# A change to a kernel

A Trainium2 kernel in raw Bass. Each change is traced through the code before it is run; then its result is given, and at the end why.

## The inputs

The reference program's inputs, by name, type and shape:

~~~text
x: float32 [16, 128, 256]
ctx_1024: float32 [16, 128, 256]
mask_Bx1xS2_ik1: int32 [16, 1, 128]
L0_ffn_in_proj_w: float32 [4, 768, 256]
L0_ffn_in_proj_b: float32 [4, 768]
L0_ffn_out_proj_w: float32 [4, 256, 256]
L0_ffn_out_proj_b: float32 [4, 256]
L0_ffn_ln1_w: float32 [4, 256]
L0_ffn_ln1_b: float32 [4, 256]
L0_ffn_lin1_w: float32 [4, 1024, 256]
L0_ffn_lin1_b: float32 [4, 1024]
L0_ffn_lin2_w: float32 [4, 256, 1024]
L0_ffn_lin2_b: float32 [4, 256]
L0_ffn_ln2_w: float32 [4, 256]
L0_ffn_ln2_b: float32 [4, 256]
L0_ffn_gate_w: float32 [4, 256]
L0_ffn_gate_b: float32 [4]
L1_xattn_Wq: float32 [256, 256]
L1_xattn_bq: float32 [256]
L1_xattn_Wk: float32 [256, 256]
L1_xattn_bk: float32 [256]
L1_xattn_Wv: float32 [256, 256]
L1_xattn_bv: float32 [256]
L1_xattn_Wo: float32 [256, 256]
L1_xattn_bo: float32 [256]
L1_ffn_index_b: int32 [512]
L1_ffn_index_t: int32 [512]
L1_ffn_sw1: float32 [128, 256]
L1_ffn_sb1: float32 [128]
L1_ffn_sw2: float32 [128, 256]
L1_ffn_sb2: float32 [128]
L1_ffn_sw3: float32 [256, 128]
L1_ffn_sb3: float32 [256]
L1_ffn_s_ln_g: float32 [128]
L1_ffn_s_ln_b: float32 [128]
L1_ffn_sg_w: float32 [1, 256]
L1_ffn_sg_b: float32 [1]
L1_ffn_eg_w: float32 [8, 256]
L1_ffn_eg_b: float32 [8]
L1_ffn_exp_bias: float32 [8]
L1_ffn_ew1: float32 [8, 128, 256]
L1_ffn_eb1: float32 [8, 128]
L1_ffn_ew2: float32 [8, 128, 256]
L1_ffn_eb2: float32 [8, 128]
L1_ffn_ew3: float32 [8, 256, 128]
L1_ffn_eb3: float32 [8, 256]
L1_ffn_sel_ln_g: float32 [128]
L1_ffn_sel_ln_b: float32 [128]
~~~

## The kernel

This version passes the check below. Parts that the changes do not touch are left out, as marked.

~~~python
import concourse.bass as bass
from concourse import mybir
from contextlib import ExitStack
B, S, D = 16, 128, 256
KC = D // 128
H, HD = 16, 16
E, TOPK = 4, 2
DFF = 1024
FC = DFF // 128
EM, HM, M = 8, 128, 512
MT = M // 128
UNITS = B * TOPK
# ... lines 13 to 17 left out
W_QKV, W_OUT, W_L1, W_L2 = 0, KC * 3 * D, KC * 4 * D, KC * 4 * D + KC * DFF
W_EXP = W_L2 + FC * D
W_ALL = E * W_EXP
# ... lines 21 to 32 left out
R_STAGE, R_TVEC, R_COMB = 0, 2 * TCH + 160, 2304
# ... lines 34 to 39 left out
B_QK = DFF
B_ALL = DFF + 2 * D
def encoder_kernel(nc, x_d, ctx_d, mask_d, w_d, wc_d, vec_d, vc_d, b1_d, gw_d, gb_d, tw_d, tvec_d, tg_d, tb_d,
# ... lines 43 to 47 left out
    ds = bass.ds
    stack = ExitStack()
    with stack:
        def sb(name, shape, dt=f32):
            return stack.enter_context(nc.sbuf_tensor(name, shape, dt))
        ps = stack.enter_context(nc.psum_tensor("ps", [128, 8, 512], f32))
        x = sb("x", [128, B * D])
        w_hi = sb("w_hi", [128, W_ALL], bf16)
        w_lo = sb("w_lo", [128, W_ALL], bf16)
        vec = sb("vec", [128, V_ALL])
        b1hl = sb("b1hl", [128, B_ALL], bf16)
# ... lines 59 to 91 left out
        xh = sb("xh", [128, KC, 128], bf16)
        xl = sb("xl", [128, KC, 128], bf16)
        h = sb("h", [128, DFF])
        hh = sb("hh", [128, FC, 128], bf16)
        hl = sb("hl", [128, FC, 128], bf16)
# ... lines 97 to 115 left out
        comb = vec[:, R_COMB:R_COMB + MT * 3 * D]
        rows = w_lo[:, W_ALL - 16 * M:].bitcast(f32).rearrange("p (k m) -> p k m", m=M)
# ... lines 118 to 121 left out
        def sem(name):
            return stack.enter_context(nc.semaphore(name))
        (x_in0, x_in1, x_in2, ctx_in00, ctx_in01, ctx_in10, ctx_in11, cst_in, kst_in, mask_in, w_in0, w_in1, vec_in, b1_in, gw_in, wc_in, vc_in,
         tvec_in) = (sem(n) for n in (
# ... lines 126 to 128 left out
        cst_ready, ones_ready, vones_ready, b1_zero, b1_hi, b1_ready, w_hi_ready, w_lo_ready, wc_hi_ready, wc_ready = (
            sem(n) for n in ("cst_ready", "ones_ready", "vones_ready", "b1_zero", "b1_hi", "b1_ready", "w_hi_ready",
                             "w_lo_ready", "wc_hi_ready", "wc_ready"))
        (a_stats, a_var, a_veps, a_rstd, a_q, a_T, a_hi, a_split, a_s, a_m01, a_neg, a_sm, a_sn, a_max, a_bias,
         a_p, a_pT, a_pTs, a_pv, a_rsum, a_keep, a_x, a_gstats, a_gvar, a_gveps, a_grstd, a_g, a_gm, a_gmean) = (
            sem("a_" + n) for n in ("stats", "var", "veps", "rstd", "q", "T", "hi", "split", "s", "m01", "neg", "sm",
                                    "sn", "max", "bias", "p", "pT", "pTs", "pv", "rsum", "keep", "x", "gstats", "gvar",
                                    "gveps", "grstd", "g", "gm", "gmean"))
        g_prod, g_log, g_fill, g_dve, g_exp, g_ready = (
            sem("g_" + n) for n in ("prod", "log", "fill", "dve", "exp", "ready"))
        (y_stats, y_var, y_veps, y_rstd, y_ready, yT_psum, yT_hi, yT_ready) = (
            sem("y_" + n) for n in ("stats", "var", "veps", "rstd", "ready", "T_psum", "T_hi", "T_ready"))
        (qk_psum, v_psum, v_sb, qkT_hi, qk_split, s_psum, m_max, m_hi, m_split, mT_psum, mT_sb, st_psum,
         pT_a, pT_b, oT_psum, oT_sb, o_row, o_rsum, o_sb, oo_psum, oo_hi, oo_split, proj_psum, ybo_ready) = (
            sem(n) for n in ("qk_psum", "v_psum", "v_sb", "qkT_hi", "qk_split", "s_psum", "m_max", "m_hi",
                             "m_split", "mT_psum", "mT_sb", "st_psum", "pT_a", "pT_b", "oT_psum", "oT_sb", "o_row",
                             "o_rsum", "o_sb", "oo_psum", "oo_hi", "oo_split", "proj_psum", "ybo_ready"))
        (res1, l1_stats, l1_var, l1_veps, l1_rstd, l1_xn, l1_g, x1_ready, x1b_ready) = (
            sem(n) for n in ("res1", "l1_stats", "l1_var", "l1_veps", "l1_rstd", "l1_xn", "l1_g", "x1_ready",
                             "x1b_ready"))
        (x1T_psum, x1T_hi, x1T_split, h_a, h_b, h_sb_a, h_sb_b, hT_a, hT_b, hh_a, hh_b, hl_a, hl_b, ff_psum,
         res2, l2_stats, l2_var, l2_veps, l2_rstd, l2_xn, l2_g, y2_ready, x_acc) = (
            sem(n) for n in ("x1T_psum", "x1T_hi", "x1T_split", "h_a", "h_b", "h_sb_a", "h_sb_b", "hT_a", "hT_b",
                             "hh_a", "hh_b", "hl_a", "hl_b", "ff_psum", "res2", "l2_stats", "l2_var", "l2_veps",
                             "l2_rstd", "l2_xn", "l2_g", "y2_ready", "x_acc"))
        c_ctx, tw_in0, tw_in1, tw_hi, tw_lo, s_comb, s_shared, s_out = (
            sem("c_" + n) for n in ("ctx", "tw_in0", "tw_in1", "tw_hi", "tw_lo", "comb", "shared", "out"))
        s_stats, s_var, s_veps, s_rstd, s_y, s_yT, s_yhi, s_ysplit, s_h, s_hb, s_e, s_e1, s_r, s_a = (
            l1_stats, l1_var, l1_veps, l1_rstd, l1_xn, x1T_psum, x1T_hi, x1T_split, h_a, h_sb_a, h_b, h_sb_b, l1_g, hT_a)
        s_g, s_gst, s_gvar, s_gveps, s_grs, s_gn, s_gg, s_z, s_zT, s_zhi, s_zsplit, s_o, s_sh, s_sum = (
            hT_b, l2_stats, l2_var, l2_veps, l2_rstd, l2_xn, l2_g, y2_ready, hh_b, hh_a, hl_a, ff_psum, res2, x1_ready)
        tg_in, tb_in, idx_in, row_in, tg_hi, tg_split, d_gidx, d_sidx, d_idx, d_gather, d_gshared, d_chain, d_out = (
            sem("d_" + n) for n in ("tg_in", "tb_in", "idx_in", "row_in", "tg_hi", "tg_split", "gidx", "sidx", "idx", "gather", "gshared",
                                    "chain", "out"))
        d_xT, d_xhi, d_xsplit, d_gl, d_gb, d_ge, d_sel, d_diff, d_we, d_oT, d_oTs = (
            a_T, a_hi, a_split, a_s, a_bias, a_p, a_max, a_keep, a_pTs, a_pT, a_m01)
        d_bc, d_ohb, d_xm, d_h, d_e, d_var, d_veps, d_rstd, d_gn, d_gg, d_z, d_zT, d_zhi, d_zsplit, d_zm, d_o, d_fin = (
            a_pv, a_neg, a_gm, a_x, a_rsum, a_var, a_veps, a_rstd, a_q, a_g, a_sm, a_sn, a_gstats, a_gvar, a_grstd,
            a_gmean, a_gveps)
        C1, D1 = UNITS + 1, B + 1
        tg = sb("tg", [128, KC, EM + 1])
        tg_h = sb("tg_h", [128, KC, EM + 1], bf16)
        tg_l = sb("tg_l", [128, KC, EM + 1], bf16)
        tb = v[0:EM, :, :].rearrange("p h k -> p (h k)")
        ids = sb("ids", [128, 10, MT])
        gidx = sb("gidx", [128, MT], i32)
        sidx = sb("sidx", [128, MT], i32)
        dg = stage[:, 0, 0:9 * MT * (EM + 1)].rearrange("p (k t e) -> p k t e", k=9, t=MT)
        dsm = sb("dsm", [128, 8, MT])
        de = y2
        ohT = h[0:EM, 512:512 + M]
        ohTb = o[0:EM, :].bitcast(bf16)
        free = T_ALL
        ohb = w_hi[:, free:free + MT * EM * 128].rearrange("p (t e k) -> p t e k", t=MT, k=128)
        free += MT * EM * 128
        xm = w_hi[:, free:free + 2 * EM * 2 * KC * 128].rearrange("p (a e c k) -> p a e c k", a=2, e=EM, k=128)
        free += 2 * EM * 2 * KC * 128
        zm = w_hi[:, free:free + 2 * EM * 2 * 128].rearrange("p (a e c k) -> p a e c k", a=2, e=EM, k=128)
        xT = w_lo[:, T_ALL:T_ALL + MT * 2 * KC * 128].rearrange("p (t c k) -> p t c k", t=MT, k=128)
        zT = w_lo[:, T_ALL + 2048:T_ALL + 2560].rearrange("p (a c k) -> p a c k", a=2, k=128)
# ... lines 189 to 202 left out
        yca_hi, yca_lo = (ycT_hi, hh), (ycT_lo, hl)
        block = stack.enter_context(nc.Block())
        @block.sync
        def _(sp):
# ... lines 207 to 225 left out
            def bias_rows(e):
                sp.dma_start(vec[:, ds(e * V_EXP, V_EXP)],
                             vec_d[:, ds(e * V_EXP, V_EXP)].broadcast_to([128, V_EXP])).then_inc(vec_in, 16)
            def next_of_pair(i, parity, with_ctx):
                for j in range(2):
                    sp.wait_ge(w_lo_ready, i * 2 + (j + 1))
                    sp.dma_start(stage[:, j, :], w_d[:, ds(i * (2 * WCH) + (2 + j) * WCH, WCH)]).then_inc(
                        w_in1 if j else w_in0, 16)
                    if with_ctx:
                        sp.wait_ge(a_x, i * 2 + (j + 1))
                        sp.dma_start(ctx_a[parity][j], ctx_d[:, ds(i * (2 * D) + (4 + j) * D, D)]).then_inc(
# ... lines 237 to 249 left out
            sp.dma_start(ctxc[:, :], ctx_d[:, 0:D]).then_inc(c_ctx, 16)
            sp.wait_ge(yT_psum, B + 1)
            sp.dma_start(ctxc[:, :], ctx_d[:, D:2 * D]).then_inc(c_ctx, 16)
            sp.wait_ge(yT_psum, B + 2)
            sp.dma_start(ctxc[:, :], ctx_d[:, 2 * D:3 * D]).then_inc(c_ctx, 16)
            sp.wait_ge(y2_ready, UNITS)
            sp.dma_start(tstage[:, 0, :], tw_d[:, 0:TCH]).then_inc(tw_in0, 16)
            sp.dma_start(tstage[:, 1, :], tw_d[:, TCH:2 * TCH]).then_inc(tw_in1, 16)
# ... lines 258 to 262 left out
            def next_weights(c, j):
                sp.wait_ge(tw_lo, c - 1)
                sp.dma_start(tstage[:, j, :], tw_d[:, ds(c * TCH, TCH)]).then_inc(tw_in1 if j else tw_in0, 16)
            def next_context(b):
                sp.wait_ge(yT_psum, b + B)
                sp.dma_start(ctxc[:, :], ctx_d[:, ds(b * D, D)]).then_inc(c_ctx, 16)
            def put_tokens(b):
                sp.wait_ge(s_y, b + C1)
                sp.dma_start(comb_d[ds(b * S, S), 0:D], x[:, ds(b * D, D)]).then_inc(s_comb, 16)
                sp.dma_start(comb_d[ds(b * S, S), D:2 * D], t1[:, :]).then_inc(s_comb, 16)
            def put_shared(b):
                sp.wait_ge(s_sum, b + C1)
                sp.dma_start(shared_d[ds(b * S, S), :], acc[:, :]).then_inc(s_shared, 16)
                sp.dma_start(out[ds(b * S, S), :], fin[:, :]).then_inc(s_out, 16)
# ... lines 277 to 299 left out
            sp.wait_ge(s_comb, 16 * 2 * B)
            sp.wait_ge(s_shared, 16 * (B + 1))
            sp.wait_ge(s_out, 16 * (B + 1))
            sp.wait_ge(d_out, 16 * MT)
        @block.tensor
        def _(pe):
            mm = nc.tensor.matmul
            def transposed(src, bank, c0, n):
                for j in range(n):
                    last = nc.tensor.transpose(ps[:, bank, c0 + 128 * j:c0 + 128 * (j + 1)], src(j), ident)
                return last
            def split_products(dst, lhs_hi, lhs_lo, rhs_hi, rhs_lo, chunks, first=True, final=True):
                for j in range(chunks):
                    mm(dst, lhs_hi(j), rhs_hi(j), start=(first and j == 0), stop=False)
                    mm(dst, lhs_lo(j), rhs_hi(j), start=False, stop=False)
                    last = mm(dst, lhs_hi(j), rhs_lo(j), start=False, stop=(final and j == chunks - 1))
# ... lines 316 to 318 left out
            def gate_means(i):
                for j in range(2):
                    pe.wait_ge(a_g, i * 2 + (j + 1))
                    for c in range(KC):
                        last = mm(ps[:, 4 * j + 3, c:c + 1], tg2[j][:, 128 * c:128 * c + 128], ones[:, 0:1],
                                  start=True, stop=True)
                    last.then_inc(a_gm, 1)
            def pair(i, parity, gate, turn):
                n = [i * 2 + (j + 1) for j in range(2)]
                ctx = ctx_a[parity]
                for j in range(2):
# ... lines 330 to 332 left out
                    transposed(lambda c: ctx[j][:, 128 * c:128 * c + 128], 4 * j, 256, KC).then_inc(a_T, 1)
# ... lines 334 to 338 left out
                if gate is not None:
                    gate_means(gate)
# ... lines 341 to 343 left out
                for j in range(2):
                    pe.wait_ge(a_pTs, n[j])
                    if gate is not None:
                        pe.wait_ge(a_gmean, gate * 2 + (j + 1))
                    mm(ps[:, 4 * j + 3, 0:D], h[:, 512 + 128 * j:640 + 128 * j], ctx[j],
# ... lines 349 to 356 left out
            for c in range(KC):
                last = mm(ps[:, 5, 0:B * E], ones[:, :], gprod[:, c, :, :].rearrange("p b e -> p (b e)"),
                          start=(c == 0), stop=(c == KC - 1))
            last.then_inc(g_log, 1)
            def dense(bank, count):
                for _ in range(count):
                    mm(ps[:, bank, :], identb[:, :], kst[:, 0:512], start=True, stop=True)
            def prep(k, with_ctx, bank=4):
                pe.wait_ge(y_ready, k + 1)
                last = transposed(lambda c: y[:, 128 * c:128 * c + 128], bank, 0, KC)
                if with_ctx:
                    pe.wait_ge(c_ctx, (k - (B - 1)) * 16)
                    last = transposed(lambda c: ctxc[:, 128 * c:128 * c + 128], bank, 256, KC)
                last.then_inc(yT_psum, 1)
            def w_of(base, wh, wl, off, stride, width):
                return (lambda c: wh[:, ds(base + off + c * stride, width)],
                        lambda c: wl[:, ds(base + off + c * stride, width)])
            def row_of(e):
                return kst[:, ds(e + K_ROW, 1)].broadcast_to([128, 128])
            def projection_qk(n, k, base, e):
                pe.wait_ge(yT_ready, k + 1)
                for j in range(4):
                    dst = ps[:, 4, 128 * j:128 * j + 128]
                    mm(dst, b1hl[:, B_QK + 128 * j:B_QK + 128 * j + 128], row_of(e), start=True, stop=False)
                    for c in range(KC):
                        src = KC + c if base is None and j >= 2 else c
                        off = W_QKV + c * 3 * D + 128 * j
                        if base is None:
                            w1, w2 = wc_hi[:, off:off + 128], wc_lo[:, off:off + 128]
                        else:
                            w1, w2 = w_hi[:, ds(base + off, 128)], w_lo[:, ds(base + off, 128)]
                        mm(dst, w1, ycT_hi[:, src, :], start=False, stop=False)
                        mm(dst, w1, ycT_lo[:, src, :], start=False, stop=False)
                        last = mm(dst, w2, ycT_hi[:, src, :], start=False, stop=(c == KC - 1))
                last.then_inc(qk_psum, 1)
            def projection_v(n, base):
                if not isinstance(n, int) or n > 1:
                    pe.wait_ge(res1, n - 1)
                w = w_of(0, wc_hi, wc_lo, W_QKV + 2 * D, 3 * D, D) if base is None else w_of(
                    base, w_hi, w_lo, W_QKV + 2 * D, 3 * D, D)
                s0 = KC if base is None else 0
                split_products(ps[:, 5, 0:D], lambda c: ycT_hi[:, s0 + c, :], lambda c: ycT_lo[:, s0 + c, :], *w,
                               KC).then_inc(v_psum, 1)
            def scores(n, causal):
                pe.wait_ge(qkT_hi, n + 1)
                if causal:
                    for g in range(4):
                        mm(ps[:, g, :], identb[:, :], causb[:, 0:1, :].broadcast_to([128, 4, 128]),
                           start=True, stop=False)
                for c in range(KC):
                    for g in range(4):
                        r = slice(32 * g, 32 * g + 32)
                        last = mm(att[:, g, 2 * c:2 * c + 2, :], qh[r, c, :], khm[r, c, :, :],
# ... lines 410 to 415 left out
            def scores_T(n, causal):
                pe.wait_ge(qk_split, n + 1)
                pe.wait_ge(mT_sb, n + 1)
                if causal:
                    for g in range(4):
                        mm(ps[:, g, :], identb[:, :], causb[:, 1:2, :].broadcast_to([128, 4, 128]),
                           start=True, stop=False)
                for c in range(KC):
                    for s in range(2):
                        terms = ((khm, qh), (khm, ql), (klm, qh), (None, None))
                        for k, (kt, qt) in enumerate(terms):
                            for g in range(4):
# ... lines 428 to 431 left out
                                last = mm(att[:, g, 2 * c + s, :], lhs, rhs, start=(not causal and k == 0), stop=stop)
                            if 4 * (2 * c + s) + k == 15:
                                last.then_inc(st_psum, 1)
            def values(n, bank):
                pe.wait_ge(v_sb, n + 1)
                for g in range(4):
# ... lines 438 to 441 left out
                    for c in range(KC):
                        for s in range(2):
                            hd = head(g, c, s)
                            a, j = hd // 4, hd % 4
                            last = mm(ps[32 * j:32 * j + 32, bank, 128 * a:128 * a + 128], v[:, hd, :],
# ... lines 447 to 450 left out
                transposed(lambda a: oT[:, a, :], bank, 0, 4).then_inc(o_row, 1)
            def o_transposes(n, m):
                pe.wait_ge(o_sb, n + 1)
                if m is not None:
                    pe.wait_ge(v_sb, m + 1)
                transposed(lambda c: o[:, 128 * c:128 * c + 128], 5, 256, KC).then_inc(oo_psum, 1)
            def out_proj(n, base):
                pe.wait_ge(oo_split, n + 1)
                w = w_of(0, wc_hi, wc_lo, W_OUT, D, D) if base is None else w_of(base, w_hi, w_lo, W_OUT, D, D)
                split_products(ps[:, 5, 0:D], lambda c: ooh[:, c, :], lambda c: ool[:, c, :], *w,
                               KC).then_inc(proj_psum, 1)
            def x1_transposes(n):
                pe.wait_ge(x1_ready, n + 1)
                transposed(lambda c: x1[:, 128 * c:128 * c + 128], 6, 0, KC).then_inc(x1T_psum, 1)
            def hidden(n, half, base, e):
                if half == 0:
# ... lines 467 to 488 stand in the diff
                if j0 == 4:
                    pe.wait_ge(hl_b, n + 1)
                last = split_products(ps[:, 7, 0:D], lambda j: hh[:, j0 + j, :], lambda j: hl[:, j0 + j, :],
                                      lambda j: w_hi[:, ds(base + (W_L2 + (j0 + j) * D), D)],
                                      lambda j: w_lo[:, ds(base + (W_L2 + (j0 + j) * D), D)],
                                      j1 - j0, first=(j0 == 0), final=(j1 == FC))
                if j1 == FC:
                    last.then_inc(ff_psum, 1)
            def expert(u):
                return pe.value_load(chosen[0:1, ds(u, 1)], min_val=0, max_val=E - 1)
            def weights_of(u):
                e = expert(u)
                return e * W_EXP, e
            def places(u):
                known = {}
                def place(j):
                    if j not in known:
                        known[j] = weights_of(u[j])
                    return known[j]
                return place
            def block(u, j, k, place, next_k, causal_n=False, causal_m=False):
                n, m = u[j], u[j + 1]
                f = u[j - 1] if j > 0 else None
                m_base, m_e = (None, E) if causal_m else place(j + 1)
                if f is not None:
                    place(j - 1)
                if not causal_n:
# ... lines 516 to 532 stand in the diff
                o_transposes(n, m)
                scores(m, causal_m)
                if f is not None:
                    second(f, 0, 4, place(j - 1)[0])
                out_proj(n, None if causal_n else place(j)[0])
                if f is not None:
                    second(f, 4, FC, place(j - 1)[0])
                if next_k is not None:
                    pe.wait_ge(yT_ready, next_k + 1)
                if f is not None:
                    dense(6, 2)
                shift_transpose(m)
                if f is not None:
                    dense(6, 1)
            pe.wait_ge(g_ready, 1)
            pe.wait_ge(w_lo_ready, B)
            pe.wait_ge(w_hi_ready, B)
# ... lines 550 to 571 left out
            def sh_transposes(f):
                pe.wait_ge(s_y, f + C1)
                transposed(lambda c: t1[:, 128 * c:128 * c + 128], 7, 0, KC).then_inc(s_yT, 1)
            def sh_hidden(f):
                pe.wait_ge(s_ysplit, f + C1)
                split_products(ps[:, 7, 256:256 + 2 * HM], lambda c: xh[:, c, :], lambda c: xl[:, c, :],
                               *w_of(0, w_hi, w_lo, T_S12, 2 * HM, 2 * HM), KC).then_inc(s_h, 1)
            def sh_z(g):
                pe.wait_ge(s_z, g + C1)
                transposed(lambda c: h[:, 512:512 + HM], 6, 256, 1).then_inc(s_zT, 1)
            def sh_out(g):
                pe.wait_ge(s_zsplit, g + C1)
                split_products(ps[:, 6, 0:D], lambda c: hh[:, 0, :], lambda c: hl[:, 0, :],
                               *w_of(0, w_hi, w_lo, T_S3, D, D), 1).then_inc(s_o, 1)
            def block_c(b, parts, first_weights=False):
# ... lines 587 to 594 left out
                if "att" in parts:
                    if "sh2" in parts and not (isinstance(b, int) and b == 2):
                        pe.wait_ge(s_sh, b + (C1 - 3))
                    values(n, 6)
                if "sh1" in parts:
                    if first_weights:
                        pe.wait_ge(tw_lo, 2)
                        pe.wait_ge(tw_hi, 2)
# ... lines 603 to 610 left out
                if "next" in parts and "sh1" in parts:
                    pe.wait_ge(s_hb, b + (C1 - 1))
# ... lines 613 to 621 left out
                if "next" in parts:
                    if "prep" in parts:
                        pe.wait_ge(yT_ready, b + (B + 3))
                    if "sh1" in parts:
                        pe.wait_ge(s_hb, b + (C1 - 1))
# ... lines 627 to 636 left out
            pe.wait_ge(tw_lo, B)
            pe.wait_ge(tw_hi, B)
            pe.wait_ge(d_gather, 16 * MT)
            for t in range(MT):
                last = transposed(lambda c: comb[:, t * 3 * D + D + 128 * c:t * 3 * D + D + 128 * c + 128], 4 + t // 2,
# ... lines 642 to 657 left out
            def choice(t):
                if t > 0:
                    pe.wait_ge(d_ohb, D1 + t - 1)
                for e in range(EM):
                    last = mm(ps[:, 6 + e // 4, 128 * (e % 4):128 * (e % 4) + 128],
# ... lines 663 to 665 left out
            def chosen_products(dst, bias, t, masked, chunks, w0, stride):
                mm(dst, ohT[:, 128 * t:128 * t + 128], bias, start=True, stop=False)
                for e in range(EM):
                    for c in range(chunks):
                        w = slice(w0 + c * stride + D * e, w0 + c * stride + D * e + D)
                        mm(dst, masked[:, e, c, :], w_hi[:, w], start=False, stop=False)
                        mm(dst, masked[:, e, chunks + c, :], w_hi[:, w], start=False, stop=False)
                        last = mm(dst, masked[:, e, c, :], w_lo[:, w], start=False, stop=(e == EM - 1 and c == chunks - 1))
# ... lines 674 to 693 left out
        def _(act):
            A = nc.scalar.activation
            def copy(dst, src):
                return nc.scalar.copy(dst, src)
            act.wait_ge(cst_in, 16)
            copy(identb[:, :], ident)
            def pair(i):
                n = [i * 2 + (j + 1) for j in range(2)]
                for j in range(2):
                    act.wait_ge(a_T, n[j])
                    copy(yca_hi[j][:, 0:4, :], ps[:, 4 * j, :].rearrange("p (c k) -> p c k", k=128)).then_inc(a_hi, 1)
                act.wait_ge(w_in0, i * 16 + 16)
                copy(w_hi[:, ds(i * (2 * WCH), WCH)], stage[:, 0, :]).then_inc(w_hi_ready, 1)
                for j in range(2):
                    act.wait_ge(a_bias, n[j])
                    A(ta[j][:, 0:128], ta[j][:, 128:256], ACT.Exp, bias=mx[:, 8 * j + 1:8 * j + 2], scale=SCALE_A,
                      accum_out=mx[:, 8 * j + 2:8 * j + 3]).then_inc(a_p, 1)
                for j in range(2):
                    act.wait_ge(a_pT, n[j])
                    copy(h[:, 512 + 128 * j:640 + 128 * j], ps[:, 4 * j + 2, 0:128]).then_inc(a_pTs, 1)
                act.wait_ge(w_in1, i * 16 + 16)
                copy(w_hi[:, ds(i * (2 * WCH) + WCH, WCH)], stage[:, 1, :]).then_inc(w_hi_ready, 1)
            pair(0)
            act.wait_ge(kst_in, 16)
            copy(kst[:, :], kraw).then_inc(cst_ready, 1)
# ... lines 719 to 722 left out
            for c0, width, rows_f in b1f:
                last = copy(b1hl[0:NROW, c0:c0 + width], rows_f)
# ... lines 725 to 727 left out
            copy(wc_hi, wc_raw).then_inc(wc_hi_ready, 1)
            act.wait_ge(g_dve, 2)
            A(gl[:, 2, :], gl[:, 1, :], ACT.Exp).then_inc(g_exp, 1)
            def prep(k, n, bank=4):
                act.wait_ge(yT_psum, k + 1)
                copy(ycT_hi[:, 0:n, :], ps[:, bank, 0:128 * n].rearrange("p (c k) -> p c k", k=128)).then_inc(yT_hi, 1)
            def qk_hi(n):
                act.wait_ge(qk_psum, n + 1)
                copy(qh[:, :, :], ps[:, 4, 0:D].rearrange("p (c k) -> p c k", k=128))
                kk = ps[:, 4, D:2 * D].rearrange("p (c k) -> p c k", k=128)
                for s in range(2):
                    last = A(khm[:, :, s, :], kk, ACT.Copy, scale=mask_eo[s])
                last.then_inc(qkT_hi, 1)
            def shift(n):
                act.wait_ge(mT_psum, n + 1)
                copy(mT[:, :], ps[:, 4, 0:64].bitcast(bf16)).then_inc(mT_sb, 1)
            def exps(n):
                act.wait_ge(st_psum, n + 1)
                for a, done in ((0, pT_a), (1, pT_b)):
                    A(pT[:, 8 * a:8 * a + 8, :].rearrange("p h q -> p (h q)"),
                      ps[:, 2 * a:2 * a + 2, :].rearrange("p g k -> p (g k)"), ACT.Exp, scale=SCALE_H).then_inc(done, 1)
            def o_evict(n, bank=0):
                act.wait_ge(oT_psum, n + 1)
                copy(oT[:, :, :], ps[:, bank, :].rearrange("p (a q) -> p a q", q=128)).then_inc(oT_sb, 1)
            def oo(n):
                act.wait_ge(oo_psum, n + 1)
                copy(ooh[:, :, :], ps[:, 5, D:2 * D].rearrange("p (c k) -> p c k", k=128)).then_inc(oo_hi, 1)
            def x1_hi(n):
                act.wait_ge(x1T_psum, n + 1)
# ... lines 757 to 767 stand in the diff
                exps(n)
                if f is not None:
                    relu(f, 0)
                if m is not None:
                    qk_hi(m)
# ... lines 773 to 784 stand in the diff
            qk_hi(0)
            shift(0)
            block(0, 1, None, 1)
            block(1, 2, 0, None)
            with act.Fori(1, B - 1) as b:
                block(b * 2, b * 2 + 1, (b - 1) * 2 + 1, b + 1)
                block(b * 2 + 1, b * 2 + 2, b * 2, None)
            block(UNITS - 2, UNITS - 1, UNITS - 3, B, 2 * KC)
            block(UNITS - 1, UNITS, UNITS - 2, B + 1, 2 * KC)
            block(UNITS, UNITS + 1, UNITS - 1, B + 2, 2 * KC)
            def tw(c, turn, j):
                act.wait_ge(tw_in1 if j else tw_in0, turn * 16)
                copy(w_hi[:, ds(c * TCH, TCH)], tstage[:, j, :]).then_inc(tw_hi, 1)
            def sh_y(f):
                act.wait_ge(s_yT, f + C1)
                copy(xh[:, :, :], ps[:, 7, 0:D].rearrange("p (c k) -> p c k", k=128)).then_inc(s_yhi, 1)
            def sh_e(f):
                act.wait_ge(s_hb, f + C1)
                A(de[:, 0:HM], h[:, 0:HM], ACT.Exp, scale=-1.0).then_inc(s_e, 1)
            def sh_zhi(g):
                act.wait_ge(s_zT, g + C1)
                copy(hh[:, 0, :], ps[:, 6, 256:256 + HM]).then_inc(s_zhi, 1)
# ... lines 807 to 837 left out
            copy(tg_h[:, :, :], tg[:, :, :]).then_inc(tg_hi, 1)
            for i in range(2):
                act.wait_ge(d_xT, D1 + i)
                copy(xT[:, 2 * i:2 * i + 2, 0:KC, :],
                     ps[:, 4 + i, :].rearrange("p (t c k) -> p t c k", t=2, k=128)).then_inc(d_xhi, 1)
            act.wait_ge(d_gb, D1)
            A(dg[:, 1, :, :], dg[:, 0, :, :], ACT.Exp, scale=-1.0).then_inc(d_ge, 1)
            act.wait_ge(d_oT, D1)
            copy(ohTb, ps[0:EM, 4, :]).then_inc(d_oTs, 1)
            copy(ohT, ps[0:EM, 4, :]).then_inc(d_oTs, 1)
            act.wait_ge(d_diff, D1)
            A(dsm[:, 4, :], dsm[:, 3, :], ACT.Exp, scale=-1.0).then_inc(d_we, 1)
            def choice(t):
                act.wait_ge(d_bc, D1 + t)
                copy(ohb[:, t, :, :], ps[:, 6:8, :].rearrange("p a (e k) -> p (a e) k", k=128)).then_inc(d_ohb, 1)
            def hidden_exp(t):
                act.wait_ge(d_h, D1 + t)
                copy(qk[:, 256 * (t % 2):256 * (t % 2) + 256], ps[:, t % 2, 0:2 * HM])
                A(de[:, HM * (t % 2):HM * (t % 2) + HM], ps[:, t % 2, 0:HM], ACT.Exp, scale=-1.0).then_inc(d_e, 1)
            def z_hi(t):
                act.wait_ge(d_zT, D1 + t)
                copy(zT[:, t % 2, 0, :], ps[:, 4 + t % 2, 0:HM]).then_inc(d_zhi, 1)
# ... lines 860 to 863 left out
        def _(dve):
            tt, ts, stt, cp = (nc.vector.tensor_tensor, nc.vector.tensor_scalar, nc.vector.scalar_tensor_tensor,
# ... lines 866 to 872 left out
            def normalized(dst, src, i):
                return ts(dst, src, mv[:, i, 0:1], rs[:, i, :], ALU.subtract, ALU.mult)
            nc.vector.memset(ones[:, :], 1.0).then_inc(ones_ready, 1)
            nc.vector.memset(junk[:, 0:1], 0.0).then_inc(s_shared, 16)
            nc.vector.memset(junk[:, 1:2], 0.0).then_inc(s_out, 16)
            dve.wait_ge(s_shared, 16)
            dve.wait_ge(s_out, 16)
            dve.wait_ge(x_in0, 16)
            def tokens_of(i):
                return [x[:, ds(i * (2 * D) + j * D, D)] for j in range(2)]
# ... lines 883 to 885 left out
            def pair_tokens(i):
# ... lines 887 to 889 left out
                for j in range(2):
                    m01, neg = h[:, 256 * j:256 * j + S], h[:, 256 * j + S:256 * j + 2 * S]
                    mi = mask_i[:, ds(i * (2 * S) + j * S, S)]
                    ts(m01, mi, 0.0, None, ALU.not_equal).then_inc(a_m01, 1)
                    dve.wait_ge(a_m01, i * 2 + (j + 1))
                    ts(neg, m01, 1.0, -NEG / SCALE_A, ALU.subtract, ALU.mult).then_inc(a_neg, 1)
# ... lines 896 to 899 left out
            def gate_means(i):
                for j in range(2):
                    dve.wait_ge(a_gm, i * 2 + (j + 1))
                    ts(gmean[:, :, ds(i * 2 + j, 1)], ps[:, 4 * j + 3, 0:KC].rearrange("p (c o) -> p c o", o=1), 1.0 / S,
                       None, ALU.mult).then_inc(a_gmean, 1)
            def pair(i, gate, following):
                n = [i * 2 + (j + 1) for j in range(2)]
                xb = tokens_of(i)
                for j in range(2):
                    dve.wait_ge(a_hi, n[j])
                    tt(yca_lo[j][:, 0:4, :], ps[:, 4 * j, :].rearrange("p (c k) -> p c k", k=128),
                       yca_hi[j][:, 0:4, :], ALU.subtract).then_inc(a_split, 1)
                if gate is not None:
                    gate_tokens(gate)
# ... lines 914 to 928 left out
                if gate is not None:
                    gate_means(gate)
# ... lines 931 to 938 left out
                for j in range(2):
                    dve.wait_ge(a_keep, n[j])
                    dve.wait_ge(a_pv, n[j])
                    stt(xb[j], ps[:, 4 * j + 3, 0:D], mx[:, 8 * j + 4:8 * j + 5], xb[j], ALU.mult, ALU.add).then_inc(a_x, 1)
# ... lines 943 to 967 left out
            nc.vector.memset(b1hl[:, :], 0.0).then_inc(b1_zero, 1)
            dve.wait_ge(b1_hi, 1)
            for c0, width, rows_f in b1f:
                tt(b1hl[32:32 + NROW, c0:c0 + width], rows_f, b1hl[0:NROW, c0:c0 + width],
                   ALU.subtract).then_inc(b1_ready, 1)
# ... lines 973 to 987 left out
            g_link(tt(be(1), be(0), per_b(0), ALU.subtract))
# ... lines 989 to 1022 left out
            def y_low(k, n, bank=4):
                dve.wait_ge(yT_hi, k + 1)
                tt(ycT_lo[:, 0:n, :], ps[:, bank, 0:128 * n].rearrange("p (c k) -> p c k", k=128), ycT_hi[:, 0:n, :],
                   ALU.subtract).then_inc(yT_ready, 1)
            def bias_v(n, t, base):
# ... lines 1028 to 1030 left out
                tt(v[:, :, 0:HD], ps[:, 5, 0:D].rearrange("p (h d) -> p h d", d=HD),
                   t[:, ds(base + (V_QKV + 2 * D), D)].rearrange("p (h d) -> p h d", d=HD), ALU.add).then_inc(v_sb, 1)
            def qk_low(n):
                dve.wait_ge(qkT_hi, n + 1)
                tt(ql[:, :, :], ps[:, 4, 0:D].rearrange("p (c k) -> p c k", k=128), qh[:, :, :], ALU.subtract)
                kk = ps[:, 4, D:2 * D].rearrange("p (c k) -> p c k", k=128)
                for s in range(2):
                    last = stt(klm[:, :, s, :], kk, mask_eo[s], khm[:, :, s, :], ALU.mult, ALU.subtract)
                last.then_inc(qk_split, 1)
            def maxima(n):
# ... lines 1041 to 1047 left out
                tt(mtile[:, :, 1, :], many, mtile[:, :, 0, :], ALU.subtract).then_inc(m_split, 1)
# ... lines 1049 to 1055 left out
            def o_low(n):
                dve.wait_ge(oo_hi, n + 1)
                tt(ool[:, :, :], ps[:, 5, D:2 * D].rearrange("p (c k) -> p c k", k=128), ooh[:, :, :],
                   ALU.subtract).then_inc(oo_split, 1)
            def sum1(n, slot):
                dve.wait_ge(proj_psum, n + 1)
                dve.wait_ge(ybo_ready, n + 1)
                tt(t1[:, :], ps[:, 5, 0:D], ybo[:, slot, :], ALU.add).then_inc(res1, 1)
                dve.wait_ge(res1, n + 1)
                stats(t1[:, :], 1, n, l1_stats, l1_var)
            def norm1(n):
                dve.wait_ge(l1_rstd, n + 1)
                if not isinstance(n, int) or n > 0:
                    dve.wait_ge(x1b_ready, n)
                normalized(x1[:, :], t1[:, :], 1).then_inc(l1_xn, 1)
            def x1_low(n):
                dve.wait_ge(x1T_hi, n + 1)
                tt(xl[:, :, :], ps[:, 6, 0:D].rearrange("p (c k) -> p c k", k=128), xh[:, :, :],
# ... lines 1074 to 1081 stand in the diff
                tt(t2[:, :], ps[:, 7, 0:D], x1b[:, :], ALU.add).then_inc(res2, 1)
                dve.wait_ge(res2, n + 1)
                stats(t2[:, :], 2, n, l2_stats, l2_var)
            def norm2(n):
                dve.wait_ge(l2_rstd, n + 1)
                normalized(y2[:, :], t2[:, :], 2).then_inc(l2_xn, 1)
            def add_expert(n, xb):
                dve.wait_ge(y2_ready, n + 1)
                stt(xb, y2[:, :], gate_w[:, ds(n, 1)], xb, ALU.mult, ALU.add).then_inc(x_acc, 1)
            def expert(u):
                return dve.value_load(chosen[0:1, ds(u, 1)], min_val=0, max_val=E - 1)
            def at(b):
                return x[:, ds(b * D, D)]
            def block(n, slot, m, f, add, next_k, next_x, causal_m=False):
                vm = (vc, 0) if causal_m else (vec, expert(m) * V_EXP)
                if next_k is not None:
                    y_stats_of(next_x, next_k)
# ... lines 1099 to 1129 left out
            def sh_y(b):
                dve.wait_ge(s_rstd, b + C1)
                if not isinstance(b, int) or b > 0:
                    dve.wait_ge(s_comb, b * 32)
                normalized(t1[:, :], at(b), 1).then_inc(s_y, 1)
            def sh_low(f):
                dve.wait_ge(s_yhi, f + C1)
                tt(xl[:, :, :], ps[:, 7, 0:D].rearrange("p (c k) -> p c k", k=128), xh[:, :, :],
                   ALU.subtract).then_inc(s_ysplit, 1)
            def sh_bias(f):
                dve.wait_ge(s_h, f + C1)
                tt(h[:, 0:2 * HM], ps[:, 7, 256:256 + 2 * HM], tvec[:, U_S12:U_S12 + 2 * HM], ALU.add).then_inc(s_hb, 1)
            def sh_gated(f):
                dve.wait_ge(s_e, f + C1)
                ts(de[:, HM:2 * HM], de[:, 0:HM], 1.0, None, ALU.add).then_inc(s_e1, 1)
                dve.wait_ge(s_e1, f + C1)
                nc.vector.reciprocal(de[:, 0:HM], de[:, HM:2 * HM]).then_inc(s_r, 1)
                dve.wait_ge(s_r, f + C1)
                tt(h[:, 2 * HM:3 * HM], h[:, 0:HM], de[:, 0:HM], ALU.mult).then_inc(s_a, 1)
                dve.wait_ge(s_a, f + C1)
                tt(h[:, 3 * HM:4 * HM], h[:, 2 * HM:3 * HM], h[:, HM:2 * HM], ALU.mult).then_inc(s_g, 1)
                dve.wait_ge(s_g, f + C1)
                stats(h[:, 3 * HM:4 * HM], 2, f + UNITS, s_gst, s_gvar)
            def sh_gnorm(f):
                dve.wait_ge(s_grs, f + C1)
                normalized(h[:, 2 * HM:3 * HM], h[:, 3 * HM:4 * HM], 2).then_inc(s_gn, 1)
            def sh_zlow(g):
                dve.wait_ge(s_zhi, g + C1)
                tt(hl[:, 0, :], ps[:, 6, 256:256 + HM], hh[:, 0, :], ALU.subtract).then_inc(s_zsplit, 1)
            def sh_sum(g):
                dve.wait_ge(s_o, g + C1)
                dve.wait_ge(s_shared, g * 16 + 16)
                tt(acc[:, :], ps[:, 6, 0:D], tvec[:, U_S3:U_S3 + D], ALU.add).then_inc(s_sh, 1)
            def block_c(b, parts):
                n = b + UNITS
                if "prep" in parts:
                    y_stats_of(at(b + 2), b + (B + 2))
                if "sh1" in parts:
                    sh_low(b - 1)
                if "next" in parts:
                    bias_v(n + 1, vc, 0)
                if "prep" in parts:
# ... lines 1172 to 1250 left out
            tt(tg_l[:, :, :], tg[:, :, :], tg_h[:, :, :], ALU.subtract).then_inc(tg_split, 1)
            for i in range(2):
                dve.wait_ge(d_xhi, D1 + i)
                tt(xT[:, 2 * i:2 * i + 2, KC:2 * KC, :], ps[:, 4 + i, :].rearrange("p (t c k) -> p t c k", t=2, k=128),
                   xT[:, 2 * i:2 * i + 2, 0:KC, :], ALU.subtract).then_inc(d_xsplit, 1)
# ... lines 1256 to 1279 left out
            tt(dsm[:, 3, :], dg[:, 3, :, 0], dsm[:, 2, :], ALU.subtract).then_inc(d_diff, 1)
# ... lines 1281 to 1303 left out
            def mask_z(t):
                dve.wait_ge(d_zhi, D1 + t)
                tt(zT[:, t % 2, 1, :], ps[:, 4 + t % 2, 0:HM], zT[:, t % 2, 0, :], ALU.subtract).then_inc(d_zsplit, 1)
# ... lines 1307 to 1310 left out
            def final(t):
                shared = (t2, acc)[t % 2]
                if t == 0:
                    dve.wait_ge(d_gshared, 16 * MT)
                link(stt(shared[:, :], comb[:, t * 3 * D + 2 * D:(t + 1) * 3 * D], dsm[:, 4, t:t + 1],
                         comb[:, t * 3 * D:t * 3 * D + D], ALU.mult, ALU.add))
                dve.wait_ge(d_o, D1 + t)
                stt(finD[:, t * D:(t + 1) * D], ps[:, 2 + t % 2, 0:D], dsm[:, 5, t:t + 1], shared[:, :],
# ... lines 1319 to 1323 left out
            def last_of_equal(t):
                i_link(stt(row_tmp, row_key, ids[:, 4, t:t + 1], pos, ALU.is_equal, ALU.mult))
# ... lines 1326 to 1340 left out
        def _(pool):
# ... lines 1342 to 1354 left out
            def weights_low(i, j):
                pool.wait_ge(w_hi_ready, i * 2 + (j + 1))
                tt(w_lo[:, ds(i * (2 * WCH) + j * WCH, WCH)], stage[:, j, :], w_hi[:, ds(i * (2 * WCH) + j * WCH, WCH)],
                   ALU.subtract).then_inc(w_lo_ready, 1)
# ... lines 1359 to 1372 left out
            tt(wc_lo, wc_raw, wc_hi, ALU.subtract).then_inc(wc_ready, 1)
            def expert(u):
                return pool.value_load(chosen[0:1, ds(u, 1)], min_val=0, max_val=E - 1)
            def at(b):
                return x[:, ds(b * D, D)]
            def y_bias(u, k, slot, base):
# ... lines 1379 to 1381 left out
                tt(ybo[:, slot, :], y[:, :], vec[:, ds(base + V_OUT, D)], ALU.add).then_inc(ybo_ready, 1)
            def affine1(n, base):
                rstd(1, n + 1, l1_var, l1_veps, l1_rstd)
                pool.wait_ge(l1_xn, n + 1)
                tt(x1[:, :], x1[:, :], vec[:, ds(base + V_G1, D)], ALU.mult).then_inc(l1_g, 1)
                pool.wait_ge(l1_g, n + 1)
                tt(x1[:, :], x1[:, :], vec[:, ds(base + V_B1, D)], ALU.add).then_inc(x1_ready, 1)
            def x1_bias(n, base):
                pool.wait_ge(x1_ready, n + 1)
                tt(x1b[:, :], x1[:, :], vec[:, ds(base + V_L2, D)], ALU.add).then_inc(x1b_ready, 1)
            def affine2(n, base):
                pool.wait_ge(l2_xn, n + 1)
                tt(y2[:, :], y2[:, :], vec[:, ds(base + V_G2, D)], ALU.mult).then_inc(l2_g, 1)
                pool.wait_ge(l2_g, n + 1)
                tt(y2[:, :], y2[:, :], vec[:, ds(base + V_B2, D)], ALU.add).then_inc(y2_ready, 1)
            def y_root(k):
                rstd(0, k + 1, y_var, y_veps, y_rstd)
            def block(n, f, bn, bf, next_k):
# ... lines 1400 to 1402 left out
                if f is not None:
                    rstd(2, f + 1, l2_var, l2_veps, l2_rstd)
# ... lines 1405 to 1434 left out
            rstd(1, C1, s_var, s_veps, s_rstd)
            rstd(2, UNITS, l2_var, l2_veps, l2_rstd)
            affine2(UNITS - 1, bs[2])
            def tw(c, j):
                pool.wait_ge(tw_hi, c + 1)
                tt(w_lo[:, ds(c * TCH, TCH)], tstage[:, j, :], w_hi[:, ds(c * TCH, TCH)], ALU.subtract).then_inc(tw_lo, 1)
            def sh_affine(f):
                pool.wait_ge(s_gn, f + C1)
                tt(h[:, 512:512 + HM], h[:, 2 * HM:3 * HM], tvec[:, U_SG:U_SG + HM], ALU.mult).then_inc(s_gg, 1)
                pool.wait_ge(s_gg, f + C1)
                tt(h[:, 512:512 + HM], h[:, 512:512 + HM], tvec[:, U_SB:U_SB + HM], ALU.add).then_inc(s_z, 1)
            def sh_sum(g):
                pool.wait_ge(s_sh, g + C1)
                pool.wait_ge(s_out, g * 16 + 16)
                tt(fin[:, :], acc[:, :], at(g), ALU.add).then_inc(s_sum, 1)
            def block_c(b, parts, weights):
# ... lines 1451 to 1456 left out
                if "sh1" in parts:
                    rstd(2, b + (C1 - 1), s_gvar, s_gveps, s_grs)
                if "att" in parts:
                    rstd(1, b + C1, s_var, s_veps, s_rstd)
# ... lines 1461 to 1471 left out
            def gather(c0, c1, rows_d, done):
                for t in range(MT):
                    nc.gpsimd.indirect_dma_start(out=comb[:, t * 3 * D + c0:t * 3 * D + c1], out_offset=None,
# ... lines 1475 to 1477 left out
            pool.wait_ge(s_comb, 16 * 2 * B)
# ... lines 1479 to 1482 left out
            pool.wait_ge(s_shared, 16 * (B + 1))
# ... lines 1484 to 1494 left out
            pool.wait_ge(s_out, 16 * (B + 1))
# ... lines 1496 to 1524 left out
def kernel(**inputs):
# ... lines 1526 to 1540 left out
    b1 = cat([cat([f0["lin1_b"], f0["in_proj_b"][:, :2 * D]], axis=1),
              cat([np.zeros(DFF, np.float32), at["bq"], at["bk"]])[None, :]])
# ... lines 1543 to 1550 left out
    arrays = {
        "x": tokens(a["x"]), "ctx": tokens(a["ctx_1024"]), "mask": a["mask_Bx1xS2_ik1"].reshape(1, B * S),
# ... lines 1553 to 1562 left out
    comb = nc.dram_tensor("comb", (B * S, 2 * D), mybir.dt.float32, kind="Internal").ap()
    shared = nc.dram_tensor("shared", (B * S, D), mybir.dt.float32, kind="Internal").ap()
    encoder_kernel(nc, *args, out, comb, shared)
    r = run_bass_kernel_spmd(nc, [arrays], core_ids=[0])
    return np.asarray(r.results[0]["out"]).reshape(B, S, D)
~~~

## The check

Each version is built for the chip and then run in the instruction-level simulator with its race detector on. The run must end, and the outputs must be finite and agree with the reference within bounds. A version can fail by a data race, a semaphore race, a deadlock, NaN or inf, wrong values, a read of memory that it has not written, or a refusal by the build. The simulator fills memory that was never written with NaN and refuses most reads of bytes that still belong to an earlier tile.

## Change 1, to the kernel above

~~~diff
--- before.py
+++ after.py
@@ -467,22 +467,20 @@
                     pe.wait_ge(x1T_hi, n + 1)
                     if not isinstance(n, int) or n > 0:
                         pe.wait_ge(res2, n)
-                dst = ps[:, 7 - half, :]
-                def w(t, c):
-                    return t[:, ds(base + (W_L1 + 512 * half) + c * DFF, 512)]
-                mm(dst, row_of(e), b1hl[:, 512 * half:512 * half + 512], start=True, stop=False)
-                for c in range(KC):
-                    mm(dst, xh[:, c, :], w(w_hi, c), start=False, stop=False)
-                    mm(dst, xh[:, c, :], w(w_lo, c), start=False, stop=False)
+                def w(t, c, j):
+                    return t[:, ds(base + (W_L1 + 512 * half + 128 * j + c * DFF), 128)]
+                def dst(j):
+                    return ps[:, 7 - half, 128 * j:128 * j + 128]
                 if half == 0:
                     pe.wait_ge(x1T_split, n + 1)
-                for c in range(KC):
-                    last = mm(dst, xl[:, c, :], w(w_hi, c), start=False, stop=(c == KC - 1))
+                for j in range(4):
+                    b0 = 512 * half + 128 * j
+                    mm(dst(j), b1hl[:, b0:b0 + 128], row_of(e), start=True, stop=False)
+                    for c in range(KC):
+                        mm(dst(j), w(w_hi, c, j), xh[:, c, :], start=False, stop=False)
+                        mm(dst(j), w(w_hi, c, j), xl[:, c, :], start=False, stop=False)
+                        last = mm(dst(j), w(w_lo, c, j), xh[:, c, :], start=False, stop=(c == KC - 1))
                 last.then_inc(h_b if half else h_a, 1)
-            def hidden_T(n, half):
-                pe.wait_ge(h_sb_b if half else h_sb_a, n + 1)
-                transposed(lambda j: h[:, 512 * half + 128 * j:512 * half + 128 * j + 128], 7 - half, 0,
-                           4).then_inc(hT_b if half else hT_a, 1)
             def second(n, j0, j1, base):
                 if j0 == 0:
                     pe.wait_ge(hl_a, n + 1)
@@ -516,17 +514,15 @@
                     place(j)
                 scores_T(n, causal_n)
                 projection_qk(m, k, m_base, m_e)
+                if f is not None:
+                    x1_transposes(f)
                 projection_v(m, m_base)
                 if f is not None:
-                    x1_transposes(f)
                     hidden(f, 0, *place(j - 1))
                 values(n, 0)
                 if f is not None:
                     hidden(f, 1, *place(j - 1))
                 o_rows(n, 1)
-                if f is not None:
-                    hidden_T(f, 0)
-                    hidden_T(f, 1)
                 if next_k is not None:
                     pe.wait_ge(qk_split, m + 1)
                     prep(next_k, isinstance(next_k, int) and next_k >= B)
@@ -757,11 +753,8 @@
                 copy(xh[:, :, :], ps[:, 6, 0:D].rearrange("p (c k) -> p c k", k=128)).then_inc(x1T_hi, 1)
             def relu(n, half):
                 act.wait_ge(h_b if half else h_a, n + 1)
-                A(h[:, 512 * half:512 * half + 512], ps[:, 7 - half, :], ACT.Relu).then_inc(h_sb_b if half else h_sb_a, 1)
-            def h_hi(n, half):
-                act.wait_ge(hT_b if half else hT_a, n + 1)
-                copy(hh[:, 4 * half:4 * half + 4, :], ps[:, 7 - half, :].rearrange("p (c k) -> p c k", k=128)).then_inc(
-                    hh_b if half else hh_a, 1)
+                A(hh[:, 4 * half:4 * half + 4, :], ps[:, 7 - half, :].rearrange("p (c k) -> p c k", k=128),
+                  ACT.Relu).then_inc(hh_b if half else hh_a, 1)
             def block(n, m, f, next_k, tiles=KC):
                 if f is not None:
                     x1_hi(f)
@@ -773,12 +766,9 @@
                 o_evict(n)
                 if f is not None:
                     relu(f, 1)
-                    h_hi(f, 0)
                 if next_k is not None:
                     prep(next_k, tiles)
                 oo(n)
-                if f is not None:
-                    h_hi(f, 1)
                 if m is not None:
                     shift(m)
             prep(0, KC)
@@ -1074,8 +1064,8 @@
                    ALU.subtract).then_inc(x1T_split, 1)
             def h_low(n, half):
                 dve.wait_ge(hh_b if half else hh_a, n + 1)
-                tt(hl[:, 4 * half:4 * half + 4, :], ps[:, 7 - half, :].rearrange("p (c k) -> p c k", k=128),
-                   hh[:, 4 * half:4 * half + 4, :], ALU.subtract).then_inc(hl_b if half else hl_a, 1)
+                stt(hl[:, 4 * half:4 * half + 4, :], ps[:, 7 - half, :].rearrange("p (c k) -> p c k", k=128), 0.0,
+                    hh[:, 4 * half:4 * half + 4, :], ALU.max, ALU.subtract).then_inc(hl_b if half else hl_a, 1)
             def sum2(n):
                 dve.wait_ge(ff_psum, n + 1)
                 dve.wait_ge(x1b_ready, n + 1)
~~~

### Trace

1. The diff, hunk by hunk.
- `hidden`: output is now transposed, DFF on partitions and tokens on columns, in four 128-column groups. Bank 7 holds half 0, bank 6 half 1. Weights come from `w_hi`/`w_lo`, moving data from `xh`/`xl`, bias from `b1hl` with `row_of(e)`. It increments `h_a`/`h_b`.
- `hidden_T` is deleted, which removes the waits on `h_sb_a`/`h_sb_b` and the increments of `hT_a`/`hT_b`.
- PE `block`: `x1_transposes(f)` (bank 6) moves ahead of `projection_v(m)` (bank 5); the `hidden_T` calls go.
- ACT `relu`: reads PSUM and writes `hh` directly, incrementing `hh_a`/`hh_b`. The write of `h` and the increment of `h_sb_a`/`h_sb_b` go. `h_hi` is deleted.
- ACT `block`: the `h_hi` calls go.
- DVE `h_low`: `stt` with 0.0, max, subtract, into `hl`.

2. Algebra and shapes. `mm(dst(j), w(w_hi, c, j), xh[:, c, :])` takes a [128 k, 128 m] stationary operand and a [128 k, 128 tokens] moving operand, giving [128 DFF rows, 128 tokens]. For half 1, j=3, c=1 the offset is W_L1 + 512 + 384 + 1024 = W_L1 + 1920, with 128 columns ending at W_L1 + 2048 = W_L2, so it is in bounds. The bias is `b1hl[:, b0:b0 + 128]` times a broadcast row, the form `projection_qk` uses for the same orientation. `second` takes `hh[:, j0 + j, :]` as stationary, with DFF on partitions, which is exactly what `relu` now writes. The split is hi = bf16(relu(ps)) and lo = max(ps, 0) - hi, so the values agree.

3. Do four `start=True` groups in one bank harm each other? The Trainium skill's PSUM page says `first_mm` clears the bits of the whole bank in the quadrants written, but not the data. Group j has issued its last product before group j+1 starts, and the columns are disjoint. The cleared bits belong to finished groups, so this closes.

4. Is the new `stt` legal? It has one PSUM tensor, an immediate, one SBUF tensor and a bf16 SBUF output. The PSUM page allows one PSUM tensor input per VectorE instruction. The `relu` output is in SBUF. Both are legal.

5. Can `relu(f, 0)` overwrite `hh[:, 0:4, :]` while `second(f-1, ...)` reads it? `relu` waits `h_a >= f+1`. For that, PE passed `pe.wait_ge(res2, n)` with n=f, and `res2` reaches f only after `sum2(f-1)`, which waited `ff_psum >= f`. All of `second(f-1)` is complete. Half 1 follows through `h_b`, later on PE. The DVE reads of `hh` in `h_low(f-1)` preceded `hl_a`/`hl_b`, which PE waited on. No race there.

6. Banks 6 and 7. `x1_transposes(f)` writes bank 6; the previous ACT and DVE readers (`relu`, `h_low` of half 1) were ordered by `pe.wait_ge(hl_b, n + 1)` in `second(f-1)`. `hidden(f, 1)` writes bank 6 after `pe.wait_ge(x1T_split, n + 1)`, which follows both `x1_hi` and `x1_low`. `second` writes bank 7 after `hl_a`, which covers `relu(f, 0)` and `h_low(f, 0)`. `dense(6, 2)` follows the `hl_b` wait. No conflict.

7. Does moving `x1_transposes(f)` before `projection_v(m)` make a cycle? PE now waits `x1_ready >= f+1` before giving `v_psum` for m. If DVE ran `bias_v(m)` before `norm1(f)`, it would hang. The DVE block's order is left out, but `v` is a single buffer: `bias_v(m)` overwrites what `values(n, 0)` reads, so in a race-free passing kernel it must follow `values(n)`. On PE, `values(n)` stands after `hidden(f, 0)`, which waits `x1T_split >= f+1`. Hence `x1_low(f)`, and so `norm1(f)`, must precede `bias_v(m)` on DVE. No cycle from the move.

8. ACT order in phase B: `x1_hi(f)`, `exps(n)`, `relu(f,0)`, `qk_hi(m)`, `o_evict(n)`, `relu(f,1)`, `prep`, `oo`, `shift`. `hh_a` now arrives earlier than before, so DVE's `h_low` waits are met no later. PE has `hidden(f,1)` before `o_rows`, and it needs nothing from the deleted steps. Phase B runs through.

9. The removed increments: who else uses `h_sb_a`, `h_sb_b`, `hT_a`, `hT_b`? The alias lines, unchanged by the diff, give:
`s_stats, ..., s_h, s_hb, s_e, s_e1, s_r, s_a = (l1_stats, ..., h_a, h_sb_a, h_b, h_sb_b, l1_g, hT_a)` and `s_g, ... = (hT_b, ...)`.
So `s_hb` is `h_sb_a`, `s_e1` is `h_sb_b`, `s_a` is `hT_a` and `s_g` is `hT_b`. Phase C waits on them with absolute counts `f + C1`, where `C1, D1 = UNITS + 1, B + 1` and UNITS = 16 * 2 = 32, so C1 = 33.

10. Counts before the change. The ACT blocks with f not None are `block(1, 2, 0, None)`, the `Fori` over b = 1..14 (f = 1..28), and then f = 29, 30, 31. That is f = 0..31, 32 calls of `relu(f, 0)`, so `h_sb_a` ended phase B at 32. `sh_bias(0)` then did `.then_inc(s_hb, 1)`, giving 33, which met `act.wait_ge(s_hb, f + C1)` for f=0 exactly.

11. Counts after the change. `relu` increments only `hh_a`/`hh_b`, so `h_sb_a` is 0 at the end of phase B. `h_a` is still 32, so `sh_bias(0)` passes `dve.wait_ge(s_h, f + C1)` and raises `s_hb` to 1. ACT's `sh_e(0)` waits for 33. Even all B = 16 increments would reach only 16.

12. Could a left-out line top it up? The diff adds no increment, and the printed sources matched the wait of 33 exactly in the passing code; further increments would have released that wait before `sh_bias(0)` wrote `h`. So `sh_e(0)` never proceeds and `s_e` stays at 32. DVE in `sh_gated(0)` waits `dve.wait_ge(s_e, f + C1)`, 33, and stops too. PE stops at `pe.wait_ge(s_hb, b + (C1 - 1))`, which at b=1 is 33.

13. The same loss sits in `s_e1` (`dve.wait_ge(s_e1, f + C1)`), `s_a` and `s_g`; each counts from 0 instead of 32. `hh_a`, `hh_b` and `hl_a` keep their 32 increments, so `s_zhi`, `s_zT` and `s_zsplit` would be right.

14. Weighing. The rewritten hidden layer holds up in values, PSUM groups, buffer reuse and engine order. The certain fault is the missing base count of 32 on four reused semaphores. It is met on every schedule, at the first shared-expert step of phase C, where ACT waits for `s_hb >= 33` with the value at 1. No race or wrong read was found ahead of it. The forecast is a hang.

Verdict before the run: it deadlocks (chance of passing: 3 in 100).

### Result

The version deadlocked.

~~~text
DeadlockException: Deadlock detected!
simulate(): machine quiescent with 22 timeline(s) still parked — deadlock:
  core 0 I-194: parked on SemWait { wait: SyncWait { sync_type: semaphore, id: 200, ant_name: Some("l1_xn"), wait_mode: sem_ge_imm, wait_value: Some(34), wait_reg: None }, receive_overhead_ns: 0 }
  core 0 I-4338: parked on SemWait { wait: SyncWait { sync_type: semaphore, id: 209, ant_name: Some("h_sb_a"), wait_mode: sem_ge_imm, wait_value: Some(33), wait_reg: None }, receive_overhead_ns: 29 }
  core 0 I-5558: parked on SemWait { wait: SyncWait { sync_type: semaphore, id: 209, ant_name: Some("h_sb_a"), wait_mode: sem_ge_imm, wait_value: Some(33), wait_reg: None }, receive_overhead_ns: 8 }
  core 0 I-6721: parked on SemWait { wait: SyncWait { sync_type: semaphore, id: 169, ant_name: Some("y_T_hi"), wait_mode: sem_ge_imm, wait_value: Some(20), wait_reg: None }, receive_overhead_ns: 7 }
[cut]
~~~

## Trying a fix

Step 11 found it: instructions I-4338 and I-5558 wait for `h_sb_a`, the `s_hb` of the shared expert, to reach 33; it stands at 1. The printed part of the message is cut. Step 13's `h_sb_b`, `hT_a` and `hT_b` need the same 32.

~~~diff
--- before.py
+++ after.py
@@ -476,5 +476,7 @@
                 for j in range(4):
                     b0 = 512 * half + 128 * j
-                    mm(dst(j), b1hl[:, b0:b0 + 128], row_of(e), start=True, stop=False)
+                    first = mm(dst(j), b1hl[:, b0:b0 + 128], row_of(e), start=True, stop=False)
+                    if j < 2:
+                        first.then_inc(((h_sb_a, hT_a), (h_sb_b, hT_b))[half][j], 1)
                     for c in range(KC):
                         mm(dst(j), w(w_hi, c, j), xh[:, c, :], start=False, stop=False)
~~~

Each half of `hidden` runs for f = 0 to 31, so its first two bias products raise all four semaphores to 32, and `sh_bias(0)` brings `s_hb` to 33. Nothing printed in phase B waits on them. The DVE increments of phase C follow `s_h`, which a later TensorE product raises, so the counts should be ordered. The remaining risk is a fault later in phase C that the hang hid. Chance of passing: 88 in 100.

The patched version passed the check.

The pass confirms that the base of 32 on the four semaphores cures the hang and that no second fault lay behind it; the patched version was not run on a chip. It gives up a little of the clean-up: TensorE still raises four semaphores that nothing printed waits on in phase B. The message prints only the awaited count, so the try's "it stands at 1" is inferred across left-out DVE lines. The pass supports it: with ACT stopped at `sh_e(0)` ahead of the `prep` that `y_low(19)` needs, a `sh_bias(0)` placed after `y_low(19)` on DVE would have hung the patched version too.

## Why change 1 failed

The rule is count arithmetic on a semaphore that two phases share: an absolute wait assumes the count that the earlier phase leaves, and any removed increment lowers every later count. It comes from the code's alias lines and from C1. Before the change, the 32 calls for each half in `relu` and `hidden_T` supplied that base. The Trainium skill's page on debugging hangs names unsatisfiable semaphore waits as a cause, so a chip would hang too (not run).

The trace in hindsight. Steps 9 to 11 and 13 decided it, and their base of 32 holds.

Step 12 is likely false in one place: "DVE in `sh_gated(0)` waits `dve.wait_ge(s_e, f + C1)`, 33, and stops too". The message shows a wait for `y_T_hi` at 20, which in the printed code fits `y_low(19)` on DVE (k + 1 = 20), likely starved because ACT did not reach its `prep`.

Step 7 inferred the order of left-out DVE lines. The pass of the patched version bears out its conclusion that moving `x1_transposes` made no cycle.

To carry over. When a change removes a semaphore's increments, follow every alias of that semaphore into later phases and recount the base value that each absolute wait assumes.
